# A change to a kernel

A Trainium2 kernel in raw Bass. Each change is traced through the code before it is run; then its result is given, and at the end why.

## The inputs

From the reference program:

~~~python
kernel_name = 'mk_early_fusion_d1_tok_img768_r4_ad33c6'
~~~

The reference program's inputs, by name, type and shape:

~~~text
x: float32 [4, 3, 64, 64]
txt: float32 [4, 128, 192]
L0_tok_W0: float32 [64, 48]
L0_tok_b0: float32 [64]
L0_tok_W1: float32 [64, 192]
L0_tok_b1: float32 [64]
L0_tok_W2: float32 [64, 768]
L0_tok_b2: float32 [64]
L0_tok_Wf: float32 [192, 192]
L0_tok_bf: float32 [192]
L0_tok_idx0: int32 [4096]
L0_tok_idx1: int32 [1024]
L0_tok_idx2: int32 [256]
L0_attn_in_proj_w: float32 [384, 192]
L0_attn_conv_w: float32 [192, 1, 4]
L0_attn_conv_b: float32 [192]
L0_attn_dt_w: float32 [192, 192]
L0_attn_dt_b: float32 [192]
L0_attn_B_w: float32 [16, 192]
L0_attn_C_w: float32 [16, 192]
L0_attn_A_log: float32 [192, 16]
L0_attn_D_param: float32 [192]
L0_attn_out_w: float32 [192, 192]
L0_attn_ln_g: float32 [192]
L0_attn_ln_b: float32 [192]
L0_ffn_Wr: float32 [8, 192]
L0_ffn_Wi: float32 [8, 768, 192]
L0_ffn_bi: float32 [8, 768]
L0_ffn_Wo: float32 [8, 192, 768]
L0_ffn_bo: float32 [8, 192]
~~~

## The kernel

This version passes the check below. Parts that the changes do not touch are left out, as marked.

~~~python
from contextlib import ExitStack
import concourse.bass as bass
import numpy as np
from concourse import mybir
F32 = mybir.dt.float32
BF16 = mybir.dt.bfloat16
I32 = mybir.dt.int32
U32 = mybir.dt.uint32
ALU = mybir.AluOpType
ACT = mybir.ActivationFunctionType
AX_X = mybir.AxisListType.X
P = 128
NB = 4
C = 192
CB = C - P
NJ = 3
L = NJ * P
NT = NJ * NB
# ... lines 19 to 23 left out
S = 16
K = 4
U = 2 * L
E = 8
# ... lines 28 to 32 left out
W_E = W_DN + FC * C + 2
LATE = 4
CHUNK = P + K - 1
SEG = P + 2
WIDE = 6 * SEG
# ... lines 38 to 46 stand in the diff
EPS = 1e-5
TO_TILE = 1.5 * 2.0 ** 30
HALF = (P - 1) / 2
LOG1P_SCALE = 0.0051261021233726485
LOG1P_PAIRS = [(-2.32946677, 0.4346165), (-0.08503787, 3.2738333), (-1.43055841, 2.7158022), (1.00917879, 1.1116931)]
C_ID = 0
C_ROW = C_ID + P
# ... lines 54 to 57 left out
C_P = C_TILE + MT
C_ORD = C_P + 1
C_EPS = C_ORD + NT
C_LOG = C_EPS + 1
N_CST = C_LOG + len(LOG1P_PAIRS)
T_LO = 0
T_HI = T_LO + P * TOPK * NT
T_TOK = T_HI + MT * TOPK * NT
T_UP = T_TOK + TOPK * NT
T_ONE = T_UP + P
N_TAB = T_ONE + P
H_W, H_CB, H_DTB, H_D, H_A = 0, 4, 5, 6, 7
N_CH = H_A + S
def constants():
    c = np.zeros((P, N_CST + N_TAB // 2), np.float32)
    c[:, C_ID:C_ID + P] = np.eye(P)
# ... lines 74 to 76 left out
                c[64 * pair + S * part + s, C_ROW + S * pair + s] = 1
        c[64 * pair + S:64 * pair + 3 * S, C_NEG] = -1
        c[64 * pair + 2 * S:64 * pair + 3 * S, C_NEG + 1] = -1
    c[:, C_E8:C_E8 + E] = np.arange(E)
# ... lines 81 to 87 stand in the diff
    return c
def routing_table():
# ... lines 90 to 97 stand in the diff
def interpolation(n_in, copies):
    pos = np.clip((np.arange(N_IMG) + 0.5) * (n_in / N_IMG) - 0.5, 0, n_in - 1)
    lo = np.floor(pos).astype(int)
    hi = np.minimum(lo + 1, n_in - 1)
    m = np.zeros((n_in, N_IMG), np.float32)
    m[lo, np.arange(N_IMG)] += 1 - (pos - lo)
    m[hi, np.arange(N_IMG)] += pos - lo
    out = np.zeros((copies, n_in, copies, N_IMG), np.float32)
# ... lines 106 to 108 left out
def build(nc, d, out):
    with ExitStack() as ctx:
        def sb(name, shape, dt=F32):
            return ctx.enter_context(nc.sbuf_tensor(name, shape, dt))
# ... lines 113 to 132 left out
        b_sum = sb("b_sum", [P, E])
        p1 = sb("p1", [P, NT, E])
        shift = sb("shift", [P, NT])
        bo = sb("bo", [P, C])
# ... lines 137 to 143 stand in the diff
        dtu_cm = sb("dtu_cm", [P, 6 * L])
        y_cm = sb("y_cm", [P, W_E])
        decay = sb("decay", [P, RING, WIDE])
        xt_a = sb("xt_a", [P, NB * P])
# ... lines 148 to 160 left out
        gate_q = sb("gate_q", [P, MT])
# ... lines 162 to 169 left out
        tok_row = sb("tok_row", [P, MT], I32)
# ... lines 171 to 215 left out
        below, all_ones = tab[:, T_UP:T_ONE], tab[:, T_ONE:N_TAB]
        tables = decay[:, :, :].rearrange("p a c -> p (a c)")
        used = 0
        def table(parts, *dims):
            nonlocal used
            size = int(np.prod(dims))
# ... lines 222 to 227 left out
        idf = table(P, NT, TOPK)
        found = table(P, 3, MT)
        row_1 = table(P, MT)
        pad_at = table(P, MT)
        free_sum = table(P, E)
# ... lines 233 to 235 left out
        free_at = table(P, MT)
        hot = table(P, TOPK, NT, E)
        pos = table(P, NT, E)
        pos_k = table(P, TOPK, NT, E)
        slot_f = table(P, TOPK * NT)
# ... lines 241 to 244 left out
        run = small[:, E * (NT + 1):2 * E * (NT + 1)]
        slot_lo = small[:, 256:256 + TOPK * NT]
        slot_hi = small[:, 320:320 + TOPK * NT]
        all_before = small[:, 384:384 + E * NT].rearrange("p (e t) -> p e t", e=E)
# ... lines 249 to 256 stand in the diff
        w_now = [x_cm[:, 0:W_E], y_cm[:, 0:W_E]]
        gate_e8 = z_cm[:, 1536:1920].rearrange("p (t e) -> p t e", t=NT)
        gate_t = z_cm[:, 1920:2304]
        ps = ctx.enter_context(nc.psum_tensor("ps", [P, 8, 512], F32))
        def q3(t):
            return t.rearrange("p (q n) -> p q n", q=6)
        u3, z3, dt3, dtu3, y3 = (q3(t[:, 0:6 * L]) for t in (u_cm, z_cm, dt_cm, dtu_cm, y_cm))
        x3 = q3(x_cm[:, 0:6 * (L + K - 1)])
        ident = cst[:, C_ID:C_ID + P]
        x_dram = nc.dram_tensor("x_dram", [1 + NTOK, XW], F32, kind="Internal").ap()
        out_rows = out.rearrange("b l c -> (b l) c")
        bc_dram = nc.dram_tensor("bc_dram", [NJ * 2 * S, NB * P], F32, kind="Internal").ap()
# ... lines 269 to 336 left out
        gate_rdy = sem("gate_rdy")
# ... lines 338 to 351 left out
        route = sem("route")
# ... lines 353 to 355 left out
        free_ps = sem("free_ps")
        gt_ps = sem("gt_ps")
        gt_rdy = sem("gt_rdy")
        bo_ps = sem("bo_ps")
        h_final = sem("h_final")
        x_sent = sem("x_sent")
        xin_l = [sem(f"xin_l{q}") for q in range(NX)]
        xe_ps = sem("xe_ps")
        xe_rdy = sem("xe_rdy")
        up_rdy = sem("up_weights")
        dn_rdy = sem("down_weights")
# ... lines 367 to 370 left out
        y_sent = sem("y_sent")
        h_sent = sem("h_sent")
        N_TOK, N_IN, N_MIX = 11, 3, 12
        JS = [2, 0, 1]
# ... lines 375 to 381 stand in the diff
        def pool_drives(at):
            return (at + 1) // 6
        def vector_drives(at):
            return at + 1 - pool_drives(at)
# ... lines 386 to 388 left out
        def width(n):
# ... lines 390 to 392 left out
        def dt_bank(n):
            w = width(n)
# ... lines 395 to 400 left out
        def bc_bank(n):
            return ps[:, 2 if n < 2 else 5, 0:2 * width(n)]
        def packed(t, n, a):
            return t[:, 0:a * width(n)].rearrange("p (a n) -> p a n", a=a)
# ... lines 405 to 414 left out
        sums = ps[:, 6:8, :].rearrange("p b n -> p (b n)")[:, 0:6 * P]
        def attn_bank(j, b):
            return 4 * (b % 2) + b // 2 if j == NJ - 1 else 4 + b // 2
        def attn_rows(j, b):
            at = 0 if j == NJ - 1 else 256 * (b % 2)
            return ps[:, attn_bank(j, b), at:at + C + E]
        def attn_scores(j):
            if j == NJ - 1:
# ... lines 423 to 425 left out
        def expert_loop(eng, step):
            for i in range(NX):
                step(i, i)
            with eng.Fori(1, (MT - 2) // NX) as m:
                for q in range(NX):
                    step(m * NX + q, q)
            for i in range(NX * ((MT - 2) // NX), MT):
                step(i, i % NX)
# ... lines 434 to 437 left out
        ROUTE_CNT = 4
        ROUTE_EXP = 10
        ROUTE_GATES = 18
        ROUTE_LO = (22, 23)
# ... lines 442 to 447 stand in the diff
            sp.dma_start(h_tok[:, 2, :, :], d["txt"].rearrange("b p c -> p b c")).then_inc(h_ready, 16)
            sp.dma_start(cst[:, :], d["cst"][:, 0:N_CST]).then_inc(ld_cst, 16)
            sp.dma_start(ip_a[:, :], d["ip_a"]).then_inc(ld_in, 16)
            for half in range(2):
                sp.dma_start(ip_b[CB * half:CB * half + CB, :], d["ip_b"]).then_inc(ld_in, 16)
            for dst, src in ((chan[:, :, :], d["chan"]), (w1T, d["w1T"]), (w2T, d["w2T"]), (w0T, d["w0T"]),
                             (b12[:, :], d["b12"]), (b0[:, :], d["b0"]), (wf_hi, d["wf_hi"]), (wf_lo, d["wf_lo"]),
                             (i12[0:64, :], d["i1"][0:64, 0:N_IMG]), (i12[64:80, :], d["i2"][0:16, 0:N_IMG])):
                sp.dma_start(dst, src).then_inc(ld_tok, 16)
            sp.dma_start(dw[:, :, :], d["dw"]).then_inc(ld_tok, 16)
            for dst, src in ((bc[:, :, 0:3 * S], d["bc"][:, :, 0, 0:3 * S]), (bc[:, :, 3 * S:4 * S], d["bc"][:, :, 1, 0:S]),
                             (ow[:, :, 0:C], d["ow"]), (wr[:, :, :], d["wr"]), (bo[:, :], d["bo"])):
                sp.dma_start(dst, src).then_inc(ld_mix, 16)
            by_channel = d["ln_gb"].rearrange("o g c -> c o g")
            for k in range(2):
                sp.dma_start(gb_c[:, 0, k:k + 1], by_channel[0:P, :, k]).then_inc(ld_mix, 16)
                for half in range(2):
                    sp.dma_start(gb_c[CB * half:CB * half + CB, 1, k:k + 1], by_channel[P:C, :, k]).then_inc(ld_mix, 16)
            sp.dma_start(ln_gb[:, :, :], d["ln_gb"].to_broadcast([P, 2, C])).then_inc(ld_mix, 16)
            def store_bc(n):
                sp.wait_ge(bc_copied, n + 1)
                lo, hi = RUNS[n]
                for j in range(lo // P, (hi - 1) // P + 1):
                    a, b = max(lo, P * j), min(hi, P * j + P)
                    for half in range(2):
                        sp.dma_start(bc_dram.rearrange("(j s) (b t) -> j s b t", j=NJ, b=NB)
                                     [j, :, 2 * half:2 * half + 2, a - P * j:b - P * j],
                                     packed(bc_rows, n, 2)[64 * half + 2 * S:64 * half + 4 * S, :, a - lo:b - lo])\
                            .then_inc(bc_stored, 16)
            def broadcast_row(dst, row, signal):
                sp.dma_start(dst[:, 0:4 * P], bc_dram[row:row + 1, :].to_broadcast([P, 4 * P])).then_inc(signal, 16)
                for half in range(2):
                    sp.dma_start(dst[64 * half:64 * half + 64, 4 * P:6 * P],
                                 bc_dram[row:row + 1, 2 * P * half:2 * P * half + 2 * P].to_broadcast([64, 2 * P]))\
                        .then_inc(signal, 16)
            def broadcast_c(at):
                r = at % RING
                if at >= RING:
                    sp.wait_ge(hc_rdy, at - RING + 1)
                broadcast_row(c_sb[r], 2 * S * (at // S) + S + at % S, c_ready[r])
            def broadcast_b(at):
                if at >= 6:
                    sp.wait_ge(pool_driven, pool_drives(at - 6))
                broadcast_row(b_wide_sb, 2 * S * (at // S) + at % S, b_ready)
            def load_expert(e, piece, pieces):
                w = W_E // pieces
# ... lines 494 to 505 stand in the diff
            store_bc(0)
            store_bc(1)
            sp.wait_ge(bc_stored, 16 * 4)
            for at in range(RING):
# ... lines 510 to 512 left out
            for at in range(RING, STEPS):
                if at == S - 3:
                    store_bc(2)
                broadcast_c(at)
                if at == S - 2:
                    sp.wait_ge(bc_stored, 16 * 8)
# ... lines 519 to 525 stand in the diff
                if at == 2 * S + 7:
                    sp.wait_ge(summed, 2 * S + 1)
                    sp.dma_start(u_cm[:, 0:N_TAB // 2], d["cst"][:, N_CST:N_CST + N_TAB // 2]).then_inc(ld_tab, 16)
                if at >= S and at % 4 != 3 and loaded < len(loads):
                    load_expert(*loads[loaded], PIECES)
                    loaded += 1
            assert loaded == len(loads)
# ... lines 533 to 544 stand in the diff
            sp.wait_ge(y_sent, 16 * MT)
        @block.gpsimd
        def _(pool):
            pool.wait_ge(ld_idx, 16)
            def gather(dst, table, col, signal):
                pool.indirect_dma_start(dst, None, d[table], bass.IndirectOffsetOnAxis(
# ... lines 551 to 558 left out
            def add_shift(n):
                pool.wait_ge(xn_ready, n + 1)
                nc.gpsimd.tensor_tensor(h_tok[:, JS[n], :, :], h_tok[:, JS[n], :, :],
                                        ln_gb[:, 1:2, :].to_broadcast([P, NB, C]), ALU.add).then_inc(hb_rdy, 1)
# ... lines 563 to 576 left out
            def pool_drive(at):
# ... lines 578 to 581 left out
                nc.gpsimd.tensor_tensor(inner(decay[:, RING - 1, :]), chunk(dtu3, n), segments(b_wide_sb), ALU.mult)\
                    .then_inc(pool_driven, 1)
            for at in range(STEPS - 1):
# ... lines 585 to 589 left out
                if at >= 2:
                    pool.wait_ge(summed, at - 1)
                nc.gpsimd.tensor_tensor(segments(hcs[at % 2]), inner(states[at % 2]), segments(c_sb[at % RING]),
                                        ALU.mult).then_inc(hc_rdy, 1)
# ... lines 594 to 602 stand in the diff
                pool.wait_ge(gate_rdy, i - NX + 1)
                fetch(i)
            for i in range(NX):
                fetch(i)
            for i in range(MT):
                if i + NX < MT:
                    refill(i + NX)
                pool.wait_ge(y_rdy, i + 1)
                if i:
                    pool.wait_ge(y_sent, 16 * i)
                else:
                    pool.wait_ge(h_sent, 16 * NJ)
                pool.indirect_dma_start(out_rows, bass.IndirectOffsetOnAxis(
                    ap=tok_row[:, i:i + 1].bitcast(U32), axis=0), y_out[:, i % NX, :], None,
                    compute_op=ALU.add).then_inc(y_sent, 16)
        @block.tensor
        def _(pe):
            def coarse_transposes():
# ... lines 621 to 628 left out
            def router_weights():
# ... lines 630 to 633 left out
                nc.tensor.matmul(ps[:, 6, 0:E], ones_p[0:CB, :], wr[0:CB, 1, :], start=False, stop=True)\
                    .then_inc(w_sum_ps, 1)
                for at, c in ((0, slice(0, P)), (256, slice(P, C))):
                    o = ps[0:c.stop - c.start, 7, at:at + C]
                    nc.tensor.matmul(o[:, 0:P], ow[:, 0, c], ident, start=True, stop=True)
                    mm = nc.tensor.matmul(o[:, P:C], ow[0:CB, 1, c], ident[0:CB, 0:CB], start=True, stop=True)
                mm.then_inc(owt_ps, 1)
            def token_rows(n, bank, at):
                for i in range(2):
                    o = ps[:, bank, at + 4 * E * i:at + 4 * E * i + 4 * E]
                    for half in range(2):
                        b = 2 * half + i
                        nc.tensor.matmul(o[:, 2 * E * half:2 * E * half + 2 * E], xt_a[:, P * b:P * b + P], w_rt[:, 0, :],
                                         start=(half == 0), stop=False, skip_group_check=True)
                    mm = nc.tensor.matmul(o, xt_b[:, P * i:P * i + P], w_two[:, :, :].rearrange("p h e -> p (h e)"),
                                          start=False, stop=True, skip_group_check=True)
                mm.then_inc(rows_ps, 1)
# ... lines 651 to 797 left out
            def keep_warm(n, bank):
                for _ in range(n):
                    nc.tensor.matmul(ps[:, bank, 0:256], ident, cst[:, 0:256], start=True, stop=True)
# ... lines 801 to 875 left out
            def residual_rows(j):
                attn_free(j)
                pe.wait_ge(rows_rdy, NJ)
# ... lines 879 to 965 left out
            keep_warm(WARM["last rows"], 7)
            pe.wait_ge(ld_tab, 16)
            pe.wait_ge(route, ROUTE_CNT)
            rank = ps[:, 6, 0:E * (NT + 1)]
            nc.tensor.matmul(rank, all_ones, run, start=True, stop=False, skip_group_check=True)
            nc.tensor.matmul(rank.rearrange("p (e t) -> p e t", e=E)[:, :, 0:NT], below, cnt[:, :, 1:NT + 1],
                             start=False, stop=True, skip_group_check=True).then_inc(cnt_ps, 1)
            keep_warm(WARM["slots"], 7)
            for k in (1, 0):
                pe.wait_ge(route, ROUTE_LO[1 - k])
                for t in range(NT * k, NT * k + NT):
                    mm = nc.tensor.matmul(ps[:, 7, 0:(2 + k) * MT].rearrange("p (w m) -> p w m", m=MT), at_lo[:, :, t],
                                          what[:, 0:2 + k, :, t], start=(t == NT), stop=(t == NT - 1),
# ... lines 979 to 1006 stand in the diff
                if is_at_least(i, 2):
                    pe.wait_ge(xe_rdy, i - 1)
                for c in range(2):
                    mm = nc.tensor.transpose(ps[:, p, P * c:P * c + P], x_in[:, q, P * c:P * c + P], ident)
                mm.then_inc(xe_ps, 1)
            def up_ready(i):
                pe.wait_ge(xe_rdy, i + 1)
# ... lines 1014 to 1016 left out
            def up_low(i, p, first):
                w = w_now[p]
                for f in range(FC):
                    mm = nc.tensor.matmul(ps[:, 2 + 2 * p + f // 3, P * (f % 3):P * (f % 3) + P],
                                          w[:, W_UA + P * f:W_UA + P * f + P], xe[:, p, 0:P],
                                          start=first and f % 3 == 0, stop=not first, skip_group_check=True)
                return mm
            def up_high(i, p, first):
                w = w_now[p]
                for f in range(FC // 2):
                    for half in range(2):
                        r = slice(CB * half, CB * half + CB)
                        mm = nc.tensor.matmul(ps[:, 2 + 2 * p + half, P * f:P * f + P],
                                              w[r, W_UB + P * f:W_UB + P * f + P], xe[r, p, P:2 * P],
                                              start=first and f == 0, stop=not first, skip_group_check=True)
                return mm
            def down(i, p):
                pe.wait_ge(hid_rdy, 2 * i + 1)
                pe.wait_ge(dn_rdy, i + 1)
                if is_at_least(i, 2):
                    pe.wait_ge(y_rdy, i - 1)
                for f in range(FC):
                    if f == FC // 2:
                        pe.wait_ge(hid_rdy, 2 * i + 2)
# ... lines 1041 to 1049 stand in the diff
            up_high(0, 0, False).then_inc(up_ps, 1)
            pe.wait_ge(h_final, NB + 2)
            def expert_tile(i, q):
                if q % 2 == 0:
                    if is_below(i, MT - 2):
                        up_ready(i + 1)
                        up_low(i + 1, 1, True)
                        x_transposed(i + 2, (q + 2) % NX)
# ... lines 1058 to 1063 left out
                    if is_below(i, MT - 3):
                        x_transposed(i + 3, (q + 3) % NX)
# ... lines 1066 to 1069 left out
        def _(act):
# ... lines 1071 to 1086 left out
            def coarse_levels():
                act.wait_ge(ld_tok, 16 * N_TOK)
                act.wait_ge(coarse_ps, 3)
                nc.scalar.activation(y12t[0:64, :], ps[0:EMB, 0, 0:256], ACT.Identity, bias=b12[0:64, 0:1]).then_inc(coarse_sb, 1)
                nc.scalar.activation(y12t[64:128, 0:64], ps[EMB:2 * EMB, 1, 0:64], ACT.Identity, bias=b12[64:128, 0:1]).then_inc(coarse_sb, 1)
# ... lines 1092 to 1096 left out
            def out_weights_transposed():
                act.wait_ge(owt_ps, 1)
                nc.scalar.activation(owt_a, ps[:, 7, 0:C], ACT.Copy)
                nc.scalar.activation(owt_b, ps[0:CB, 7, 256:256 + C], ACT.Copy).then_inc(owt_rdy, 1)
            def token_rows(n, bank, at):
                act.wait_ge(rows_ps, n + 1)
                o = ps[:, bank, at:at + 2 * E * NB].rearrange("p (i h e) -> p h i e", i=2, h=2)
                nc.scalar.activation(p1[:, NB * JS[n]:NB * JS[n] + NB, :].rearrange("p (h i) e -> p h i e", h=2),
                                     o[:, :, :, 0:E], ACT.Copy)
                nc.scalar.activation(xn[:, JS[n], :, C:C + E].rearrange("p (h i) e -> p h i e", h=2), o[:, :, :, E:2 * E],
                                     ACT.Copy).then_inc(rows_rdy, 1)
# ... lines 1108 to 1125 left out
            def fine_level(jt):
# ... lines 1127 to 1129 left out
                nc.scalar.activation(ycat_lo[0:EMB, :], ps[0:EMB, patch_bank(jt)[1], :], ACT.Identity,
                                     bias=b0[:, 0:1]).then_inc(fine_sb, 1)
# ... lines 1132 to 1169 left out
            def convolved_part(n, g):
                act.wait_ge(conv_step, 8 * n + K * (g + 1))
                nc.scalar.activation(run_of(u3, n)[g], run_of(y3, n)[g], ACT.Silu,
                                     bias=chan[:, g, H_CB:H_CB + 1]).then_inc(u_ready, 1)
# ... lines 1174 to 1176 left out
            def absolute(n, g):
                act.wait_ge(dt_ps, 2 * n + g + 1)
                nc.scalar.activation(run_of(dt3, n)[g], dt_bank(n)[g], ACT.Abs,
                                     bias=chan[:, g, H_DTB:H_DTB + 1]).then_inc(abs_rdy, 1)
            def linear(n, g):
                nc.scalar.activation(run_of(dtu3, n)[g], dt_bank(n)[g], ACT.Relu,
                                     bias=chan[:, g, H_DTB:H_DTB + 1]).then_inc(linear_rdy, 1)
            def b_and_c_rows(n):
# ... lines 1185 to 1188 left out
                nc.scalar.activation(bc_rows[:, 0:2 * width(n)], bc_bank(n), ACT.Copy).then_inc(bc_copied, 1)
# ... lines 1190 to 1193 left out
            def squares_of(n, start=0, stop=len(LOG1P_PAIRS)):
# ... lines 1195 to 1197 left out
                for i in range(start, stop):
                    nc.scalar.activation(packed(squares[i], n, 6), dt3[:, :, RUNS[n][0]:RUNS[n][1]], ACT.Square,
                                         bias=cst[:, C_LOG + i:C_LOG + i + 1]).then_inc(square_rdy, 1)
# ... lines 1201 to 1224 left out
            for g in range(2):
                ins = nc.scalar.activation(diag[:, g, :], ident, ACT.Copy, scale=chan[:, g, H_D:H_D + 1])
            ins.then_inc(diag_rdy, 1)
# ... lines 1228 to 1280 left out
            def router_rows(j):
                act.wait_ge(shift_rdy, j + 1)
                for t in range(NB * j, NB * j + NB):
                    ins = nc.scalar.activation(xf[:, t, 0:C], h_tok[:, j, t - NB * j, :], ACT.Identity,
                                               bias=shift[:, t:t + 1], scale=rstd[:, 2, t:t + 1])
                ins.then_inc(xf_rdy, 1)
# ... lines 1287 to 1340 left out
            deviation(7)
            deviation(8)
            load_table(ACT.Exp)
            act.wait_ge(route, ROUTE_EXP)
# ... lines 1345 to 1350 stand in the diff
                act.wait_ge(up_ps, i + 1)
                if is_at_least(i, 2):
                    act.wait_ge(down_ps, i - 1)
                for f in range(FC):
                    ins = nc.scalar.activation(hid[p][:, P * f:P * f + P],
                                               ps[:, 2 + 2 * p + f // 3, P * (f % 3):P * (f % 3) + P],
                                               ACT.Gelu, bias=w_now[p][:, W_BI + f:W_BI + f + 1])
                    if f % (FC // 2) == FC // 2 - 1:
                        ins.then_inc(hid_rdy, 1)
            hidden(0, 0)
            def expert_tile(i, q):
                p = q % 2
                act.wait_ge(down_ps, i + 1)
                if is_at_least(i, NX):
                    act.wait_ge(y_sent, 16 * (i - NX + 1))
                act.wait_ge(gate_rdy, i + 1)
                nc.scalar.activation(y_out[:, q, :], ps[:, 6 + p, 0:C], ACT.Copy,
                                     scale=gate_q[:, bass.ds(i, 1)]).then_inc(y_rdy, 1)
# ... lines 1369 to 1375 left out
        def _(dve):
# ... lines 1377 to 1381 left out
            def scan_constants():
                rows = cst[:, C_ROW:C_ROW + 2 * S].rearrange("p (u s) -> p u s", u=2)
# ... lines 1384 to 1391 left out
                for r in range(RING):
                    ins = v.memset(segments(decay[:, r, :])[:, :, 0:2], 0.0)
                ins.then_inc(dve_set, 1)
            groups = 0
            inverses = 0
            def means(src, first=0):
                nonlocal groups
                norm, j = NORMS[groups]
                for b in range(first, NB):
                    ins = v.bn_stats(stats[:, b, :], src[b])
                ins.then_inc(ln_step, 1)
                groups += 1
                dve.wait_ge(ln_step, groups - groups // (3 + 2 * NJ - 1))
                for b in range(NB):
                    ins = v.bn_aggr(mv[:, norm, NB * j + b, :], stats[:, b, :])
                ins.then_inc(mean_rdy, 1)
# ... lines 1408 to 1418 left out
            def router_weights():
# ... lines 1420 to 1427 left out
                v.tensor_tensor(w_rt[:, :, E:2 * E], w_rt[:, :, 0:E], wide_e(gb_c[:, :, 0]), ALU.mult).then_inc(w_rt_step, 1)
                v.tensor_tensor(w_b[:, :, :], w_rt[:, :, 0:E], wide_e(gb_c[:, :, 1]), ALU.mult).then_inc(w_rt_step, 1)
                v.memset(w_two[:, :, :], 0.0).then_inc(w_rt_step, 1)
                dve.wait_ge(w_rt_step, 4)
                for half in range(2):
                    rows = slice(CB * half, CB * half + CB)
                    v.tensor_copy(w_two[rows, half, :], w_rt[rows, 1, :]).then_inc(w_rt_step, 1)
            def input_scores():
                dve.wait_ge(rows_rdy, NJ)
                v.tensor_tensor(p1[:, :, :], p1[:, :, :], std[:, 0, :].rearrange("p (t o) -> p t o", o=1)
                                .to_broadcast([P, NT, E]), ALU.mult).then_inc(p1_step, 1)
                dve.wait_ge(p1_step, 1)
                v.tensor_tensor(p1[:, :, :], p1[:, :, :], b_sum[:, :].rearrange("p (o e) -> p o e", o=1)
                                .to_broadcast([P, NT, E]), ALU.add).then_inc(p1_step, 1)
            def input_means(n):
                if n == 1:
                    dve.wait_ge(fused_ps, 1)
                    o = patch_bank(0)[2]
                    rows = [ps[:, o + b // 2, C * (b % 2):C * (b % 2) + C] for b in range(NB)]
                    for b in range(2):
                        ins = v.bn_stats(stats[:, b, :], rows[b])
                    ins.then_inc(low_stats, 1)
# ... lines 1450 to 1457 left out
            def input_norm(n):
                j = JS[n]
                inverse()
                for b in range(NB):
                    ins = normalise(0, xn[:, j, b, 0:C], h_tok[:, j, b, :], NB * j + b)
                ins.then_inc(xn_ready, 1)
            def linear(n, g):
                dve.wait_ge(abs_rdy, 2 * n + g + 1)
                v.tensor_scalar(run_of(dtu3, n)[g], dt_bank(n)[g], chan[:, g, H_DTB:H_DTB + 1], 0.0,
                                ALU.add, ALU.max).then_inc(linear_rdy, 1)
            def convolution(n):
                lo, hi = RUNS[n]
                for g, q in ((0, slice(0, NB)), (1, slice(NB, 6))):
# ... lines 1471 to 1473 left out
                    v.tensor_scalar(y, x3[:, q, lo + K - 1:hi + K - 1], chan[:, g, H_W + K - 1:H_W + K], None,
                                    ALU.mult).then_inc(conv_step, 1)
                    for k in range(K - 1):
                        dve.wait_ge(conv_step, at + k + 1)
                        v.scalar_tensor_tensor(y, x3[:, q, lo + k:hi + k], chan[:, g, H_W + k:H_W + k + 1], y,
                                               ALU.mult, ALU.add).then_inc(conv_step, 1)
            def split(n):
                lo, hi = RUNS[n]
                part = b_parts[:, :, lo:hi]
                rows, low = packed(bc_rows, n, 2), packed(rest, n, 2)
                dve.wait_ge(bc_copied, n + 1)
                v.tensor_copy(part, rows).then_inc(split_step, 1)
                dve.wait_ge(split_step, 5 * n + 1)
                v.scalar_tensor_tensor(low, part, cst[:, C_NEG:C_NEG + 1], rows, ALU.mult, ALU.add).then_inc(split_step, 1)
# ... lines 1488 to 1494 left out
            def softplus(n):
                lo, hi = RUNS[n]
                e, poly, dtu = dt3[:, :, lo:hi], y3[:, :, lo:hi], dtu3[:, :, lo:hi]
                for i, (_, b) in enumerate(LOG1P_PAIRS):
# ... lines 1499 to 1501 left out
                    v.scalar_tensor_tensor(poly, packed(squares[i], n, 6), b, e if i == 0 else poly,
                                           ALU.add, ALU.mult).then_inc(log_step, 1)
                dve.wait_ge(log_step, 4 * n + 4)
                dve.wait_ge(linear_rdy, 2 * n + 2)
                v.scalar_tensor_tensor(e, poly, LOG1P_SCALE, dtu, ALU.mult, ALU.add).then_inc(dt_rdy, 1)
                dve.wait_ge(dt_rdy, n + 1)
                v.tensor_tensor(dtu, e, u3[:, :, lo:hi], ALU.mult).then_inc(dtu_rdy, 1)
# ... lines 1509 to 1520 left out
            v.tensor_scalar(a_neg[:, :, :], a_neg[:, :, :], -1.0, None, ALU.mult).then_inc(a_exp, 1)
# ... lines 1522 to 1534 left out
            def state_step(at):
# ... lines 1536 to 1543 left out
                else:
                    dve.wait_ge(b_wide, vector_drives(at))
                    v.tensor_tensor(inner(wide(p)), chunk(dtu3, n), inner(wide(p)), ALU.mult).then_inc(driven, 1)
# ... lines 1547 to 1553 left out
                v.tensor_tensor_scan(states[p], fade, drive, 0.0, ALU.mult, ALU.add).then_inc(scanned, 1)
            def chunk_output(j):
                dve.wait_ge(summed, S * (j + 1))
                v.tensor_tensor(chunk(y3, j), segments(sums), chunk(z3, j), ALU.mult).then_inc(y_step, 1)
            scores = 0
            def scored(ins):
                nonlocal scores
                scores += 1
                ins.then_inc(score_step, 1)
# ... lines 1563 to 1567 left out
            def residual(j):
                dve.wait_ge(attn_ps, j + 1)
                means([attn_rows(j, b)[:, 0:C] for b in range(NB)])
                for b in range(NB):
                    ins = normed_rows(j, b)
                ins.then_inc(rr_rdy, 1)
# ... lines 1574 to 1586 left out
            def new_h(j):
                for b in range(NB):
                    t = NB * j + b
                    ins = v.scalar_tensor_tensor(h_tok[:, j, b, :], rr(b), rstd[:, 1, t:t + 1], h_tok[:, j, b, :],
                                                 ALU.mult, ALU.add)
                ins.then_inc(h_new, 1)
# ... lines 1593 to 1599 left out
            def largest(j):
                for t in range(NB * j, NB * j + NB):
                    ins = v.max(top_v[:, t, :], logit[:, t, :])
                ins.then_inc(top_step, 1)
                dve.wait_ge(top_step, 2 * j + 1)
            def its_experts(j):
                for t in range(NB * j, NB * j + NB):
                    ins = v.max_index(top_i[:, t, :], top_v[:, t, :], logit[:, t, :])
                ins.then_inc(top_step, 1)
            def last_product():
# ... lines 1610 to 1612 left out
                v.tensor_tensor(segments(hcs[(STEPS - 1) % 2]), inner(states[(STEPS - 1) % 2]),
                                segments(c_sb[(STEPS - 1) % RING]), ALU.mult).then_inc(last_hc, 1)
            for at in range(STEPS):
# ... lines 1616 to 1629 left out
                else:
# ... lines 1631 to 1634 left out
                    elif s == 8:
                        if n == 1:
                            dve.wait_ge(hb_rdy, NJ)
# ... lines 1638 to 1651 left out
            dve.wait_ge(attn_ps, NJ)
            for b in (0, 2):
                ins = v.bn_stats(stats[:, b, :], attn_rows(2, b)[:, 0:C])
            ins.then_inc(half_step, 1)
            dve.wait_ge(half_step, 1)
            for b in (0, 2):
                ins = v.bn_aggr(mv[:, 1, 2 * NB + b, :], stats[:, b, :])
            ins.then_inc(half_step, 1)
            dve.wait_ge(half_step, 2)
            for b in (0, 2):
                ins = normed_rows(2, b)
            ins.then_inc(rr_rdy, 1)
            v.memset(gate_e8, 0.0).then_inc(dve_set, 1)
            dve.wait_ge(attn_ps, NJ + 1)
            for b in (1, 3):
                ins = v.bn_stats(stats[:, b, :], attn_rows(2, b)[:, 0:C])
            ins.then_inc(half_step, 1)
            dve.wait_ge(half_step, 3)
            for b in (1, 3):
                ins = v.bn_aggr(mv[:, 1, 2 * NB + b, :], stats[:, b, :])
            ins.then_inc(mean_rdy, 1)
# ... lines 1673 to 1679 left out
            at_r = 0
            def rt(ins):
                nonlocal at_r
                at_r += 1
                ins.then_inc(route, 1)
                dve.wait_ge(route, at_r)
            def over_e(a):
                return a.rearrange("p (t o) -> p t o", o=1).to_broadcast([P, NT, E])
            dve.wait_ge(top_step, 2 * NJ)
# ... lines 1689 to 1698 left out
            for b in (1, 3):
                ins = normed_rows(2, b)
            ins.then_inc(rr_rdy, 1)
            dve.wait_ge(rr_rdy, NJ + 1)
# ... lines 1703 to 1705 left out
            rank = ps[:, 6, 0:E * (NT + 1)].rearrange("p (e t) -> p e t", e=E)
# ... lines 1707 to 1710 left out
            rt(v.tensor_tensor(pos[:, :, :].rearrange("p (j b) e -> p j b e", j=NJ),
                               rank[:, :, 0:NT].rearrange("p e (b j) -> p j b e", b=NB),
                               ends[:, 0:E].rearrange("p (j b e) -> p j b e", j=1, b=1).to_broadcast([P, NJ, NB, E]),
                               ALU.add))
            row_shift(2)
            rt(v.tensor_tensor(gtmp[:, 0, :], gtmp[:, 1, :], rstd[:, 2, :], ALU.mult))
            assert at_r == ROUTE_EXP, at_r
            rt(v.tensor_tensor(pos_k[:, :, :, :], hot[:, :, :, :],
                               pos[:, :, :].rearrange("p (o t) e -> p o t e", o=1).to_broadcast([P, TOPK, NT, E]), ALU.mult))
            rt(v.tensor_reduce(slot_f, pos_k[:, :, :, :].rearrange("p k t e -> p (k t) e"), AX_X, ALU.add))
            rt(v.tensor_scalar(slot_hi, slot_f, TO_TILE, -TO_TILE, ALU.add, ALU.add))
            rt(v.tensor_tensor(slot_lo, slot_f, slot_hi, ALU.subtract))
            gate_0 = xf[:, :, C]
            dve.wait_ge(gate_e, 1)
            rt(v.tensor_scalar(gtmp[:, 1, :], gtmp[:, 0, :], 1.0, None, ALU.add))
            rt(v.reciprocal(gate_0, gtmp[:, 1, :]))
            rt(v.tensor_tensor(gate_1[:, :], gtmp[:, 0, :], gate_0, ALU.mult))
            rt(v.tensor_tensor(xf[:, :, C + 1], gate_1[:, :], gate_0, ALU.subtract))
            assert at_r == ROUTE_GATES, at_r
            dve.wait_ge(ld_tab, 16)
            rt(v.tensor_tensor(what[:, 2, :, :], slot_hi.rearrange("p (o t) -> p o t", o=1)
                               .to_broadcast([P, MT, TOPK * NT]), iota_hi, ALU.is_equal))
            v.tensor_scalar(what[:, 0, :, :], what[:, 2, :, :], cst[:, C_P:C_P + 1], None, ALU.mult).then_inc(route, 1)
            v.tensor_tensor(what[:, 1, :, :], what[:, 2, :, :], tile_no.to_broadcast([P, MT, TOPK * NT]), ALU.mult)\
                .then_inc(route, 1)
            at_r += 2
            for k in (1, 0):
                half = slice(NT * k, NT * k + NT)
                at_r += 1
                assert at_r == ROUTE_LO[1 - k], at_r
# ... lines 1741 to 1747 stand in the diff
            rt(v.tensor_tensor(pos_k[:, 1, :, :], hot[:, 1, :, :], over_e(gate_1[:, :]), ALU.mult))
            rt(v.tensor_tensor(gate_e8[:, :, 0:E], pos_k[:, 0, :, :], pos_k[:, 1, :, :], ALU.add))
            assert at_r == ROUTE_E8, at_r
            t31 = cst[:, C_TILE:C_TILE + MT].rearrange("p (m o) -> p m o", o=1).to_broadcast([P, MT, E])
            rt(v.tensor_tensor(tcmp[:, :, :], ends[:, 1:1 + E].rearrange("p (o e) -> p o e", o=1).to_broadcast([P, MT, E]),
                               t31, ALU.is_le))
            rt(v.tensor_reduce(tex[:, :], tcmp[:, :, :], AX_X, ALU.add))
            rt(v.tensor_scalar(texi[:, :], tex[0:1, :], float(E - 1), None, ALU.min))
            rt(v.scalar_tensor_tensor(not_in, cnt[:, :, 1:NT + 1], 0.0, row_no, ALU.is_equal, ALU.mult))
            rt(v.tensor_reduce(free_own, not_in, AX_X, ALU.max))
            dve.wait_ge(tok_ps, 1)
            seat = ps[:, 7, 0:3 * MT].rearrange("p (w m) -> p w m", w=3)
# ... lines 1760 to 1770 stand in the diff
                rt(v.tensor_tensor(tcmp[:, :, 0:E - 1], tcmp[:, :, 0:E - 1],
                                   free_step[:, 0:E - 1].rearrange("p (o e) -> p o e", o=1).to_broadcast([P, MT, E - 1]),
                                   ALU.mult))
# ... lines 1774 to 1781 stand in the diff
                    dve.wait_ge(hid_rdy, 2 * i - 2)
                v.tensor_copy(w_now[p][:, 0:W_DN], w_all[:, bass.ds(e * W_E, W_DN)]).then_inc(up_rdy, 1)
            def down_weights(i, p):
                e = dve.value_load(texi[0:1, bass.ds(i, 1)], min_val=0, max_val=E - 1)
                if is_at_least(i, 2):
                    dve.wait_ge(down_ps, i - 1)
                v.tensor_copy(w_now[p][:, W_DN:W_E], w_all[:, bass.ds(e * W_E + W_DN, W_E - W_DN)]).then_inc(dn_rdy, 1)
            def tokens(i, p):
# ... lines 1790 to 1817 stand in the diff
                    up_weights(i + 2, p)
                if is_below(i, MT - 1):
                    down_weights(i + 1, 1 - p)
                if is_below(i, MT - 2):
                    tokens(i + 2, p)
                    gates(i + 2, (q + 2) % NX)
# ... lines 1824 to 1878 left out
~~~

## The check

Each version is built for the chip and then run in the instruction-level simulator with its race detector on. The run must end, and the outputs must be finite and agree with the reference within bounds. A version can fail by a data race, a semaphore race, a deadlock, NaN or inf, wrong values, a read of memory that it has not written, or a refusal by the build. The simulator fills memory that was never written with NaN and refuses most reads of bytes that still belong to an earlier tile.

## Change 1, to the kernel above

~~~diff
--- before.py
+++ after.py
@@ -38,9 +38,7 @@
 RING = 3
 PIECES = 4
 TOPK = 2
-CW = C + CB
-XW = CW + TOPK
-XF = C + TOPK
+XW = C + TOPK
 NTOK = NB * L
 NX = 4
 MT = (TOPK * NTOK + E * (P - 1)) // P
@@ -81,7 +79,7 @@
     c[:, C_MASK:C_MASK + E * (NT + 1)] = (np.arange(E * (NT + 1)) % (NT + 1) != 0)
     c[:, C_TILE:C_TILE + MT] = P * np.arange(MT) - HALF
     c[:, C_P] = np.arange(P)
-    c[:, C_ORD:C_ORD + NT] = P * np.arange(1, 1 + NT) + np.arange(P)[:, None]
+    c[:, C_ORD:C_ORD + NT] = P * np.arange(NB - 1, NB - 1 + NT) + np.arange(P)[:, None]
     c[:, C_EPS] = EPS
     c[:, C_LOG:N_CST] = [a for a, _ in LOG1P_PAIRS]
     c[:, N_CST:] = routing_table()
@@ -90,8 +88,7 @@
     t = np.zeros((P, N_TAB), np.float32)
     t[:, T_LO:T_HI] = np.repeat(np.arange(P) - HALF, TOPK * NT)
     t[:, T_HI:T_TOK] = P * np.repeat(np.arange(MT), TOPK * NT)
-    j, b = np.divmod(np.arange(NT), NB)
-    t[:, T_TOK:T_UP] = np.tile(NJ * b + j + 1, TOPK)
+    t[:, T_TOK:T_UP] = np.tile(np.arange(1, NT + 1), TOPK)
     t[:, T_UP:T_ONE] = np.triu(np.ones((P, P)), 1)
     t[:, T_ONE:] = 1
     return (t.view(np.uint32) >> 16).astype(np.uint16).view(np.float32)
@@ -137,7 +134,7 @@
         w_all = sb("w_all", [P, E * W_E])
         h_tok = sb("h_tok", [P, NJ, NB, C])
         xn = sb("xn", [P, NJ, NB, C + E])
-        x_cm = sb("x_cm", [P, NT * XF])
+        x_cm = sb("x_cm", [P, NT * XW])
         u_cm = sb("u_cm", [P, 6 * L])
         z_cm = sb("z_cm", [P, 6 * L])
         dt_cm = sb("dt_cm", [P, 6 * L])
@@ -249,8 +246,8 @@
         flat = pick[:, :, :, :].rearrange("p u s c -> p (u s c)")
         at_lo = flat[:, 0:P * TOPK * NT].rearrange("p (s t) -> p s t", s=P)
         what = flat[:, P * TOPK * NT:(P + 3 * MT) * TOPK * NT].rearrange("p (w m t) -> p w m t", w=3, m=MT)
-        xf = x_cm[:, 0:NT * XF].rearrange("p (t c) -> p t c", t=NT)
-        x_in = dt_cm[:, 0:NX * XW].rearrange("p (n c) -> p n c", n=NX)
+        xf = x_cm[:, 0:NT * XW].rearrange("p (t c) -> p t c", t=NT)
+        x_in = dt_cm[:, 0:NX * 2 * P].rearrange("p (n c) -> p n c", n=NX)
         xe = u_cm[:, 512:1024].rearrange("p (n c) -> p n c", n=2)
         hid = [u_cm[:, 1024:1792], z_cm[:, 0:F]]
         y_out = dtu_cm[:, 0:NX * C].rearrange("p (n c) -> p n c", n=NX)
@@ -375,7 +372,7 @@
         RUNS = [(2 * P + K - 1, L), (0, P), (P, 2 * P + K - 1)]
         NORMS = [(0, 2), (0, 0), (0, 1), (1, 0), (2, 0), (1, 1), (2, 1), (1, 2), (2, 2)]
         WARM = {"input weights": 10, "coarse levels": 2, "fine patches": 2, "patches": 7, "normed rows": 7, "convolution": 2,
-                "first step": 10, "last rows": 11, "slots": 20, "bias rows": 1, "first tile": 4}
+                "first step": 10, "last rows": 11, "slots": 23, "seats": 2, "bias rows": 3, "first tile": 3}
         STEPS = NJ * S
         def by_pool(at):
             return at % 6 == 5
@@ -442,6 +439,7 @@
         ROUTE_BEFORE = 24
         ROUTE_E8 = 26
         ROUTE_TOKENS = 33
+        ROUTE_READ = 34
         @block.sync
         def _(sp):
             sp.dma_start(gidx[:, :], d["gidx"]).then_inc(ld_idx, 16)
@@ -494,12 +492,10 @@
                 at = W_E * e + w * piece
                 sp.dma_start(w_all[:, at:at + w], d["w_all"][:, at:at + w]).then_inc(ld_exp, 16)
             def x_rows(j, c0, c1):
-                return x_dram[1:1 + NTOK, :].rearrange("(p b j) c -> j p b c", b=NB, j=NJ)[j, :, :, c0:c1]
-            def send_rows(j):
+                return x_dram[1:1 + NTOK, c0:c1].rearrange("(p j b) c -> j p b c", b=NB, j=NJ)[j]
+            def send_rows(j, width):
                 sp.wait_ge(xf_rdy, j + 1)
-                sp.dma_start(x_rows(j, 0, C), xf[:, NB * j:NB * j + NB, 0:C]).then_inc(x_sent, 16)
-            def send_gates(j):
-                sp.dma_start(x_rows(j, C, XW), xf[:, NB * j:NB * j + NB, P:XF]).then_inc(x_sent, 16)
+                sp.dma_start(x_rows(j, 0, width), xf[:, NB * j:NB * j + NB, 0:width]).then_inc(x_sent, 16)
             sp.dma_start(x_dram[0:1, 0:C], d["bo"][E:E + 1, :]).then_inc(x_sent, 16)
             sp.dma_start(x_dram[0:1, C:XW], d["bo"][E + 1:E + 2, 0:XW - C]).then_inc(x_sent, 16)
             loads = [(e, p) for e in (*range(E - LATE), E - 1) for p in range(PIECES)]
@@ -519,7 +515,7 @@
                 if by_pool(at - RING) and at - RING + 6 < STEPS:
                     broadcast_b(at - RING + 6)
                 if at > S and at % S == 14:
-                    send_rows(at // S - 1)
+                    send_rows(at // S - 1, C)
                 if at == S:
                     sp.wait_ge(xt_ready, 6)
                     sp.wait_ge(dtu_rdy, 3)
@@ -533,12 +529,11 @@
             sp.wait_ge(summed, STEPS)
             for e in range(E - LATE, E - 1):
                 load_expert(e, 0, 1)
-            send_rows(2)
             sp.wait_ge(route, ROUTE_GATES)
+            sp.dma_start(x_rows(0, C, XW), xf[:, 0:NB, C:XW]).then_inc(x_sent, 16)
+            send_rows(2, XW)
             for j in range(NJ):
-                send_gates(j)
-            sp.wait_ge(h_final, NB + 2)
-            for j in range(NJ):
+                sp.wait_ge(h_final, NB if j < 2 else NB + 2)
                 sp.dma_start(out_rows.rearrange("(b j p) c -> j p b c", b=NB, j=NJ)[j], h_tok[:, j, :, :])\
                     .then_inc(h_sent, 16)
             sp.wait_ge(h_sent, 16 * NJ)
@@ -594,9 +589,9 @@
                 if by_pool(at + RING):
                     pool_drive(at + RING)
             pool.wait_ge(route, ROUTE_TOKENS)
-            pool.wait_ge(x_sent, 16 * (2 * NJ + 2))
+            pool.wait_ge(x_sent, 16 * (NJ + 4))
             def fetch(i):
-                pool.indirect_dma_start(x_in[:, i % NX, :], None, x_dram, bass.IndirectOffsetOnAxis(
+                pool.indirect_dma_start(x_in[:, i % NX, 0:XW], None, x_dram, bass.IndirectOffsetOnAxis(
                     ap=tok_in[:, i:i + 1].bitcast(U32), axis=0)).then_inc(xin_l[i % NX], 16)
             def refill(i):
                 pool.wait_ge(xe_ps, i - NX + 1)
@@ -979,28 +974,27 @@
                                           skip_group_check=True)
             mm.then_inc(tok_ps, 1)
             pe.wait_ge(route, ROUTE_BEFORE)
-            nc.tensor.matmul(ps[:, 6, NJ * P:NJ * P + E * NT], all_ones, all_before.rearrange("p e t -> p (e t)"),
+            nc.tensor.matmul(ps[:, 1, 0:E * NT], all_ones, all_before.rearrange("p e t -> p (e t)"),
                              start=True, stop=True, skip_group_check=True).then_inc(free_ps, 1)
+            keep_warm(WARM["seats"], 0)
             pe.wait_ge(route, ROUTE_E8)
             for j in range(NJ):
                 mm = nc.tensor.transpose(ps[:, 6, P * j:P * j + P],
                                          gate_e8[:, NB * j:NB * j + NB, :].rearrange("p t e -> p (t e)"), ident)
             mm.then_inc(gt_ps, 1)
+            keep_warm(WARM["bias rows"], 0)
             pe.wait_ge(gt_rdy, 1)
-            pe.wait_ge(route, ROUTE_TOKENS)
-            keep_warm(WARM["bias rows"], 7)
             for b in range(NB):
                 for j in range(2):
-                    mm = nc.tensor.matmul(ps[:, b, 256 * j:256 * j + C], gate_t[32 * b:32 * b + E, P * j:P * j + P],
+                    mm = nc.tensor.matmul(ps[:, 2 + b, 256 * j:256 * j + C], gate_t[32 * b:32 * b + E, P * j:P * j + P],
                                           bo[32 * b:32 * b + E, :], start=True, stop=True)
                 mm.then_inc(bo_ps, 1)
+            pe.wait_ge(route, ROUTE_READ)
             for b in range(NB):
-                if b >= 2:
-                    pe.wait_ge(bo_ps, NB + b - 1)
-                nc.tensor.matmul(ps[:, 4 + b % 2, 256 * (b // 2):256 * (b // 2) + C],
+                nc.tensor.matmul(ps[:, 6 + b % 2, 256 * (b // 2):256 * (b // 2) + C],
                                  gate_t[32 * b:32 * b + E, 2 * P:3 * P], bo[32 * b:32 * b + E, :],
                                  start=True, stop=True).then_inc(bo_ps, 1)
-            keep_warm(WARM["first tile"], 7)
+            keep_warm(WARM["first tile"], 1)
             def x_transposed(i, q):
                 p = q % 2
                 pe.wait_ge(xin_l[q], 16 * (i // NX + 1) if isinstance(i, int) else (i - q) * (16 // NX) + 16)
@@ -1041,9 +1035,8 @@
                     mm = nc.tensor.matmul(ps[:, 6 + p, 0:C], hid[p][:, P * f:P * f + P],
                                           w_now[p][:, W_DN + C * f:W_DN + C * f + C], start=(f == 0), stop=(f == FC - 1))
                 mm.then_inc(down_ps, 1)
-            pe.wait_ge(h_final, 1)
             x_transposed(0, 0)
-            pe.wait_ge(h_final, NB)
+            pe.wait_ge(h_final, 2)
             up_ready(0)
             up_low(0, 0, True)
             x_transposed(1, 1)
@@ -1345,6 +1338,9 @@
             nc.scalar.activation(gtmp[:, 0, :], gtmp[:, 0, :], ACT.Exp).then_inc(gate_e, 1)
             router_rows(2)
             nc.scalar.activation(std[:, 0, 0:1], std[:, 0, 1:2], ACT.Gelu)
+            act.wait_ge(route, ROUTE_GATES)
+            act.dma_start(x_dram[1:1 + NTOK, C:XW].rearrange("(p j b) c -> j p b c", b=NB, j=NJ)[1],
+                          xf[:, NB:2 * NB, C:XW]).then_inc(x_sent, 16)
             act.wait_ge(gt_ps, 1)
             nc.scalar.activation(gate_t, ps[:, 6, 0:NJ * P], ACT.Copy).then_inc(gt_rdy, 1)
             def hidden(i, p):
@@ -1741,7 +1737,7 @@
                 v.tensor_tensor(at_lo[:, :, half], slot_lo[:, half].rearrange("p (o t) -> p o t", o=1)
                                 .to_broadcast([P, P, NT]), iota_lo[:, :, half], ALU.is_equal).then_inc(route, 1)
             row_no = cst[:, C_ORD:C_ORD + NT].rearrange("p (o t) -> p o t", o=1).to_broadcast([P, E, NT])
-            rt(v.scalar_tensor_tensor(all_before, rank[:, :, 0:NT], float(P), row_no, ALU.add, ALU.is_equal))
+            rt(v.scalar_tensor_tensor(all_before, rank[:, :, 0:NT], float(NJ * P), row_no, ALU.add, ALU.is_equal))
             assert at_r == ROUTE_BEFORE, at_r
             v.tensor_tensor(pos_k[:, 0, :, :], hot[:, 0, :, :], gate_0.rearrange("p (t o) -> p t o", o=1)
                             .to_broadcast([P, NT, E]), ALU.mult)
@@ -1760,11 +1756,12 @@
             rt(v.tensor_copy(found[:, :, :], seat))
             rt(v.scalar_tensor_tensor(tok_in[:, :], found[:, 0, :], float(NT), found[:, 1, :], ALU.mult, ALU.add))
             assert at_r == ROUTE_TOKENS, at_r
+            dve.wait_ge(free_ps, 1)
+            rt(v.tensor_reduce(free_sum, ps[:, 1, 0:E * NT].rearrange("p (e t) -> p e t", e=E),
+                               AX_X, ALU.add))
+            assert at_r == ROUTE_READ, at_r
             def token_rows():
-                dve.wait_ge(free_ps, 1)
-                rt(v.tensor_reduce(free_sum, ps[:, 6, NJ * P:NJ * P + E * NT].rearrange("p (e t) -> p e t", e=E),
-                                   AX_X, ALU.add))
-                rt(v.tensor_scalar(free_sum, free_sum, float(P - 1), None, ALU.add))
+                rt(v.tensor_scalar(free_sum, free_sum, float(NJ * P - 1), None, ALU.add))
                 rt(v.scalar_tensor_tensor(free_sum, free_own, 0.0, free_sum, ALU.is_equal, ALU.mult))
                 rt(v.tensor_tensor(free_own, free_own, free_sum, ALU.add))
                 rt(v.tensor_tensor(free_step[:, 0:E - 1], free_own[:, 1:E], free_own[:, 0:E - 1], ALU.subtract))
@@ -1774,8 +1771,11 @@
                 rt(v.tensor_reduce(free_at, tcmp[:, :, 0:E - 1], AX_X, ALU.add))
                 rt(v.tensor_scalar(pad_at, found[:, 1, :], 0.0, None, ALU.is_equal))
                 rt(v.scalar_tensor_tensor(pad_at, free_at, free_own[:, 0:1], pad_at, ALU.add, ALU.mult))
-                rt(v.scalar_tensor_tensor(row_1, found[:, 1, :], float(P), found[:, 0, :], ALU.mult, ALU.add))
-                rt(v.scalar_tensor_tensor(tok_row[:, :], row_1, float(-P), pad_at, ALU.add, ALU.add))
+                rt(v.scalar_tensor_tensor(row_1, found[:, 1, :], float(NJ * P), found[:, 0, :], ALU.mult, ALU.add))
+                for j in range(1, NJ):
+                    rt(v.tensor_scalar(free_at, found[:, 1, :], NB * j + 0.5, float(-P * (NJ * NB - 1)), ALU.is_gt, ALU.mult))
+                    rt(v.tensor_tensor(row_1, row_1, free_at, ALU.add))
+                rt(v.scalar_tensor_tensor(tok_row[:, :], row_1, float(-NJ * P), pad_at, ALU.add, ALU.add))
             def up_weights(i, p):
                 e = dve.value_load(texi[0:1, bass.ds(i, 1)], min_val=0, max_val=E - 1)
                 if is_at_least(i, 2):
@@ -1790,28 +1790,31 @@
                 dve.wait_ge(xe_ps, i + 1)
                 if is_at_least(i, 2):
                     dve.wait_ge(up_ps, i - 1)
-                v.tensor_copy(xe[:, p, :], ps[:, p, 0:2 * P]).then_inc(xe_rdy, 1)
+                v.tensor_copy(xe[:, p, 0:P], ps[:, p, 0:P])
+                for half in range(2):
+                    ins = v.tensor_copy(xe[CB * half:CB * half + CB, p, P:2 * P], ps[0:CB, p, P:2 * P])
+                ins.then_inc(xe_rdy, 1)
             def gates(i, q):
-                v.scalar_tensor_tensor(gate_q[:, bass.ds(i, 1)], x_in[:, q, CW + 1:XW], found[:, 2, bass.ds(i, 1)],
-                                       x_in[:, q, CW:CW + 1], ALU.mult, ALU.add).then_inc(gate_rdy, 1)
+                v.scalar_tensor_tensor(gate_q[:, bass.ds(i, 1)], x_in[:, q, C + 1:XW], found[:, 2, bass.ds(i, 1)],
+                                       x_in[:, q, C:C + 1], ALU.mult, ALU.add).then_inc(gate_rdy, 1)
             dve.wait_ge(ld_exp, 16 * (PIECES * (E - LATE + 1) + LATE - 1))
-            dve.wait_ge(x_sent, 16 * (2 * NJ + 2))
+            dve.wait_ge(x_sent, 16 * (NJ + 4))
             up_weights(0, 0)
             for b in range(NB):
                 dve.wait_ge(bo_ps, b + 1)
                 v.tensor_tensor(h_tok[:, 0:2, b, :], h_tok[:, 0:2, b, :],
-                                ps[:, b, :].rearrange("p (j c) -> p j c", j=2)[:, :, 0:C], ALU.add).then_inc(h_final, 1)
-            token_rows()
+                                ps[:, 2 + b, :].rearrange("p (j c) -> p j c", j=2)[:, :, 0:C], ALU.add).then_inc(h_final, 1)
             tokens(0, 0)
-            gates(0, 0)
+            up_weights(1, 1)
             dve.wait_ge(bo_ps, 2 * NB)
             for h in range(2):
                 v.tensor_tensor(h_tok[:, 2, 2 * h:2 * h + 2, :], h_tok[:, 2, 2 * h:2 * h + 2, :],
-                                ps[:, 4:6, 256 * h:256 * h + C], ALU.add).then_inc(h_final, 1)
-            up_weights(1, 1)
+                                ps[:, 6:8, 256 * h:256 * h + C], ALU.add).then_inc(h_final, 1)
             tokens(1, 1)
+            gates(0, 0)
+            down_weights(0, 0)
+            token_rows()
             gates(1, 1)
-            down_weights(0, 0)
             def expert_tile(i, q):
                 p = q % 2
                 if is_below(i, MT - 2):
~~~

### Trace

1. Hunks in order.
 - Constants: `XW = C + TOPK` (194, was 258); `CW` and `XF` go.
 - `C_ORD` starts at `P*(NB-1)`; `T_TOK` becomes 1..12 repeated.
 - `x_cm` keeps its size; `x_in` has 256 columns per slot in `dt_cm`.
 - `WARM` counts change; `ROUTE_READ = 34` is new.
 - SP: `x_rows` order is (p j b); `send_rows(j, width)`; the h stores wait per j.
 - Pool: `x_sent` target is `NJ + 4`; the fetch writes columns 0:XW.
 - PE: `free_ps` matmul goes to bank 1, warm matmuls to banks 0 and 1, bias rows to banks 2..5 and 6..7; one `bo_ps` wait is removed and `h_final` waits change.
 - ACT: one gate DMA is added.
 - DVE: offsets of `NJ * P`, the `free_sum` read moved out of `token_rows`, the row formula, `tokens` as three copies, the prologue reordered.

2. Sizes. XF was 194 already, so `x_cm` stays at 12*194 = 2328 columns. `x_in` ends at 4*256 = 1024 of 2304 columns of `dt_cm`. The fetch writes 194 of each 256, and the second transpose reads 128:256. Do unwritten columns spoil the result? Columns 194..255 hold older `dt3` values, and column c of the input reaches only output partition c-128. `tokens` reads `ps[0:CB, p, P:2 * P]`, hence only columns 128..191. Closed.

3. Row numbering. `x_rows` puts (p, j, b) at row 1+12p+4j+b. `tok_in = found0 * NT + found1` with found1 = 4j+b+1 gives the same row; an empty seat gives row 0. The gates sit at columns 192 and 193, which `gates` reads as C and C+1. How `d["bo"]` row E+1 is filled is left out.

4. Output rows. For t' = 3b+j, `C_ORD` = 128(t'+3)+p, the output row plus 384. `all_before` adds 384 to rank and `free_sum` adds 383, so the first free row carries the same offset. For a real seat `row_1` = 384(4j+b+1)+p; each of the two `is_gt` terms subtracts 1408 (thresholds 4.5 and 8.5). The result minus 384 is 384b+128j+p. For j=2, b=3, p=0: 4608 - 2816 - 384 = 1408, and 3*384+256 = 1408. A pad gives row+384-384. `free_at` is reused only after `pad_at` has consumed it, with `rt` waiting each time. The arithmetic closes.

5. `x_sent`. Two DMAs for row 0, `send_rows(0, C)` at step 30, `send_rows(1, C)` at step 46, the j=0 gates, `send_rows(2, XW)`, and the ACT DMA: seven, 112. Pool and DVE wait for 16*7 = 112, so no partial count can meet it. All gate reads of `xf` wait for `ROUTE_GATES`; `up_weights(0, 0)`, which overwrites `x_cm`, follows the 112 wait. ACT has already issued the Exp with `gate_e` before its new wait on route 18, so there is no cycle.

6. PSUM reuse. Bank 1 receives `free_ps` after route 24; the DVE readers of the attention rows there precede the route chain. DVE reads bank 1 at route 34, and PE waits `ROUTE_READ` before `keep_warm(WARM["first tile"], 1)`. Bank 6 is free after `gt_rdy`, bank 7 after the `found` copy, which precedes 34. `up_low(0, 0, True)` needs banks 2 and 3, which are read by h_final 2; tile 1 uses banks 4 and 5 and `down` uses 6 and 7, both after h_final 6. Against DVE and ACT this closes.

7. PE against itself in banks 6 and 7. The removed lines were `if b >= 2: pe.wait_ge(bo_ps, NB + b - 1)`. Now b=0 (rows 0..7, row tile 0) and b=2 (rows 64..71, row tile 64) both write bank 6, all quadrants, with only b=1 (bank 7) between them. The Trainium skill's PSUM page says different row tiles may not write one bank at the same time and software must order them; the TensorE page says such matmuls start a few ns apart. No printed wait remains between them. This is an unordered write pair in one bank.

8. Prologue waits. DVE order: `up_weights(0,0)`, four h adds, `tokens(0,0)`, `up_weights(1,1)`, two h adds, `tokens(1,1)`, `gates(0,0)`, `down_weights(0,0)`, `token_rows()`, `gates(1,1)`. `tokens(0,0)` needs xe_ps 1; PE issues `x_transposed(0, 0)` before its h_final wait. `tokens(1,1)` needs xe_ps 2; PE reaches that after h_final 2 and xe_rdy 1. No cycle appears.

9. Does anything order the first scatter after `token_rows`? Pool reads `ap=tok_row[:, i:i + 1].bitcast(U32)` after `y_rdy` 1 and `h_sent` 48; `refill(4)` adds xe_ps 1 and gate_rdy 1. Its route wait was 33, reached before `token_rows`.
 - `y_rdy` 1 comes from ACT after down_ps 1 and gate_rdy 1.
 - gate_rdy 1 comes from `gates(0, 0)`, now ahead of `token_rows()`; previously it stood behind.
 - down_ps 1 needs hid_rdy 2 and dn_rdy 1; the latter comes from `down_weights(0, 0)`, also ahead of `token_rows()`.
 - `h_sent` needs h_final 6, earlier still.
 So the write of `tok_row` by the last `rt` of `token_rows` is not ordered before Pool's read at i=0 by any printed wait.

10. Could PE hide an order? `expert_tile(0, 0)` calls `up_ready(1)` (xe_rdy 2, from `tokens(1,1)`) and `x_transposed(2, 2)` (xe_rdy 1), both satisfiable without `token_rows`. Some PE lines around the first `down` are left out; the printed waits in `down` itself name only hid_rdy, dn_rdy and y_rdy. For i=1, gate_rdy 2 comes from `gates(1, 1)`, which follows `token_rows`, so later scatters are ordered; only i=0 is exposed.

11. `tokens` copies. `xe[64:128]` from `ps[0:64]` moves between partition starts on quadrant boundaries, with one PSUM input each. Only the last copy increments `xe_rdy`; the PSUM page calls VectorE's queue strict FIFO, so the last marks all three. The reader waits cover `xe` reuse through `up_ps`. Closed.

12. Weighing. Numbering, counts and bank handover to the other engines close. Two unordered pairs remain: the row-tile writes into banks 6 and 7 (step 7), met first in time, and the unprotected `tok_row` read by the first scatter (step 9). Both are races on memory. Timing may give the right values, but the race detector judges order. The forecast is a data race.

Verdict before the run: it fails with a data race (chance of passing: 10 in 100).

### Result

The version failed with a data race.

~~~text
PsumBankConflict: PSUM bank conflict (core 0): PE WRITE(ps) and the earlier PE WRITE(ps) both use PSUM bank 6, partitions 0-31, and nothing orders them: the earlier instruction is PE instruction #665 and engine PE is only synchronized with PE instructions through #653. PSUM collision: two Tensor Engine matmuls from different row tiles (stationary operands at SBUF partitions 0 and 64, tiling mode 32x128) write the same PSUM bank quadrant (partitions 0-127 and 0-127) without ordering. The PE array runs different row tiles of one tiling mode concurrently; on trn2 this is NRT error 1004 (PSUM_COLLISION) at 4 or more fp32 columns per matmul and silently wrong sums at 1-2 columns.
Prior Instruction I-1876 :  PE Matmult wait:S[route]>=34 out=[dt.float32@ps_set+3072:[[4096, 128], [1, 192]]] in=[dt.float32@bo_set:[[192, 8], [1, 192]], dt.float32@z_cm_set+2176:[[2304, 8], [1, 128]]] start_tensor_calc=True stop_tensor_calc=True tile_size=(32, 128) tile_position=(0, 0)  update:S[bo_ps]++1
Current Instruction I-1878 :  PE Matmult out=[dt.float32@ps_set+3328:[[4096, 128], [1, 192]]] in=[dt.float32@bo_set+12288:[[192, 8], [1, 192]], dt.float32@z_cm_set+149632:[[2304, 8], [1, 128]]] start_tensor_calc=True stop_tensor_calc=True tile_size=(32, 128) tile_position=(64, 0)  update:S[bo_ps]++1
~~~

## Trying a fix

Step 7: I-1876 (b=0, row tile 0) and I-1878 (b=2, row tile 64) both write bank 6, and PE is synchronized only through #653. Restore the `bo_ps` wait, for b=3 in bank 7 too. Step 9's `tok_row` gap needs `gates(0, 0)` after `token_rows()`.

~~~diff
--- before.py
+++ after.py
@@ -992,4 +992,6 @@
             pe.wait_ge(route, ROUTE_READ)
             for b in range(NB):
+                if b >= 2:
+                    pe.wait_ge(bo_ps, NB + b - 1)
                 nc.tensor.matmul(ps[:, 6 + b % 2, 256 * (b // 2):256 * (b // 2) + C],
                                  gate_t[32 * b:32 * b + E, 2 * P:3 * P], bo[32 * b:32 * b + E, :],
@@ -1812,7 +1814,7 @@
                                 ps[:, 6:8, 256 * h:256 * h + C], ALU.add).then_inc(h_final, 1)
             tokens(1, 1)
-            gates(0, 0)
             down_weights(0, 0)
             token_rows()
+            gates(0, 0)
             gates(1, 1)
             def expert_tile(i, q):
~~~

The waits ask for 5 and 6; four increments come from the first bias loop and one each from b=0 and b=1, so both can be met. `gate_rdy` 1 now follows the last `rt` of `token_rows`, which orders the first scatter through `y_rdy`. DVE waits for nothing that needs the delayed gate, so no cycle appears. The remaining risk is a further fault, hidden by the first, in reused memory whose lines are left out. Chance of passing: 85 in 100.

The patched version passed the check.

The run confirms that the patched version passes; it was not run on a chip. The restored waits cure the bank fault and give up the free start of b=2 and b=3. Moving `gates(0, 0)` was never tested alone, so the run does not prove it. It orders the first scatter, but gives up the early gate and delays `refill(4)`. A Pool wait on `route` before that scatter would keep the early gate.

## Why change 1 failed

The rule comes from the Trainium skill's PSUM page: TensorE writes from different row tiles of one tiling mode into one bank and quadrant need ordering by software, even at disjoint columns. Before the change, `if b >= 2: pe.wait_ge(bo_ps, NB + b - 1)` supplied it in banks 4 and 5. A chip would be harmed too: the page measures error 1004 at 4 or more fp32 columns per matmul, and these have 192.

The trace in hindsight. Step 7 decided it, and it holds.

The gap of steps 9 and 10 was never reported: the check stopped at the PSUM pair, and the patched version closes both at once. The printed code supports it: in change 1 `gates(0, 0)` and `down_weights(0, 0)` precede `token_rows()`, where formerly `gates(0, 0)` followed it. In the patched version `gates(0, 0)` follows again.

Step 10 rests partly on left-out PE lines, as it says. Step 3 leaves the `d["bo"]` filling open, and step 11 infers the completion of three copies from a FIFO queue. The failing result settles none of these; the passing run shows no fault in them under this check.

To carry over. When a wait between TensorE matmuls is removed or their PSUM banks are renumbered, work out each matmul's row tile from its operands' start partition, and require a completion wait or an explicit drain between two row tiles of one tiling mode that write the same bank and quadrant, even at disjoint columns.
